# A change to a kernel

A Trainium2 kernel in raw Bass. Each change is traced through the code before it is run; then its result is given, and at the end why.

## The inputs

The reference program's inputs, by name, type and shape:

~~~text
x: float32 [8, 96, 56, 56]
L0_conv_w_qkv: float32 [288, 96]
L0_conv_b_qkv: float32 [288]
L0_conv_w_dm: float32 [49, 64, 7, 7]
L0_conv_b_dm: float32 [49]
L0_conv_bias_table: float32 [49, 3]
L0_conv_w_proj: float32 [96, 96]
L0_conv_b_proj: float32 [96]
L1_conv_Wv: float32 [96, 96]
L1_conv_bv: float32 [96]
L1_conv_Wf: float32 [96, 96]
L1_conv_bf: float32 [96]
L1_conv_W1: float32 [96, 96]
L1_conv_b1: float32 [96]
L1_conv_Wc: float32 [24, 24]
L1_conv_bc: float32 [24]
L1_conv_W2: float32 [96, 96]
L1_conv_b2: float32 [96]
L1_conv_sim_alpha: float32 []
L1_conv_sim_beta: float32 []
L2_attn_w1: float32 [192, 96]
L2_attn_bn1_gamma: float32 [192]
L2_attn_bn1_beta: float32 [192]
L2_attn_bn1_mean: float32 [192]
L2_attn_bn1_var: float32 [192]
L2_attn_r: float32 [192, 192]
L2_attn_i: float32 [192, 192]
L2_attn_rb: float32 [192]
L2_attn_ib: float32 [192]
L2_attn_w2: float32 [96, 192]
L2_attn_bn2_gamma: float32 [96]
L2_attn_bn2_beta: float32 [96]
L2_attn_bn2_mean: float32 [96]
L2_attn_bn2_var: float32 [96]
L2_ffn_W1: float32 [384, 96]
L2_ffn_b1: float32 [384]
L2_ffn_W2: float32 [96, 384]
L2_ffn_b2: float32 [96]
L3_attn_Wqkv: float32 [96, 288]
L3_attn_bqkv: float32 [288]
L3_attn_Wff: float32 [96, 96]
L3_attn_bff: float32 [96]
L3_ffn_W1: float32 [384, 96]
L3_ffn_b1: float32 [384]
L3_ffn_W2: float32 [96, 384]
L3_ffn_b2: float32 [96]
~~~

## The kernel

This version passes the check below. Parts that the changes do not touch are left out, as marked.

~~~python
from contextlib import ExitStack
import concourse.bass as bass
import numpy as np
from concourse import mybir
F32 = mybir.dt.float32
F32R = mybir.dt.float32r
F16 = mybir.dt.float16
F8 = mybir.dt.float8e5
ACT = mybir.ActivationFunctionType
ALU = mybir.AluOpType
AX = mybir.AxisListType
B, C, H, W = 8, 96, 56, 56
T = H * W
TP = T + 8 * W
CH = 8 * W
NCH = T // CH
B_RUN = B
STAGE = 9
PR = 2 * W
NPR = T // PR
BANKS = 8
EPS_GN, EPS_LN = 1e-5, 1e-5
NH, HD, WIN = 3, 32, 7
TAPS = WIN * WIN
PAD = WIN // 2
MC = 7
NT = NPR + PAD
NJ = 4
QC = NPR // 2
DY = WIN + 1
PAD_STEPS = 3
YB = 14
NYB = H // YB
RUN = YB * DY
XB = 8
DXP = WIN + 2 * (XB - 1)
G, GC, M, N1 = 16, 24, 4, T // 4
J = 7
NP = N1 // J
# ... lines 40 to 48 left out
def window_rows(y0):
    out = []
    for p in range(max(0, -((4 - y0) // 2)), min(NPR - 1, (y0 + 9) // 2) + 1):
        lo, hi = max(y0, 2 * p - PAD), min(y0 + 6, 2 * p + PAD + 1)
        if lo <= hi:
            out.append((p, lo, hi))
    return out
class Banks:
    def __init__(self, keys):
        self.at = {k: (i % BANKS, i // BANKS) for i, k in enumerate(keys)}
        assert len(self.at) == len(keys)
    def __getitem__(self, key):
        return self.at[key]
# ... lines 62 to 65 left out
def make_waits(s, banks):
    def take(pe, key):
        bank, turn = banks[key]
        if turn:
            pe.wait_ge(s.bank_read[bank], turn)
    def full(eng, key):
        bank, turn = banks[key]
        eng.wait_ge(s.bank_full[bank], turn + 1)
    def moved(eng, key):
        bank, turn = banks[key]
        eng.wait_ge(s.bank_read[bank], turn + 1)
    def ps(key):
        return s.psum[:, banks[key][0], :]
    def filled(key):
        return s.bank_full[banks[key][0]]
    def emptied(key):
        return s.bank_read[banks[key][0]]
    return take, full, moved, ps, filled, emptied
def chain(eng, sem):
    n = [0]
    def link(ins):
        n[0] += 1
        ins.then_inc(sem, 1)
        eng.wait_ge(sem, n[0])
    return link
def group_norm_vector(nc, s, dve, link, full, ps, emptied, paired=False):
# ... lines 92 to 97 left out
        last = nc.vector.bn_stats(t[0:C, 16 + 6 * c:22 + 6 * c], source[0:C, c * CH:(c + 1) * CH])
    link(last)
    link(nc.vector.bn_aggr(t[0:C, 0:2], t[0:C, 16:16 + 6 * NCH]))
    nc.vector.tensor_copy(t[0:C, 2:3], t[0:C, 0:1])
    nc.vector.scalar_tensor_tensor(out=t[0:C, 3:4], in0=t[0:C, 0:1], scalar=t[0:C, 0:1], in1=t[0:C, 1:2],
                                   op0=ALU.mult, op1=ALU.add).then_inc(s.gn_moments, 1)
    full(dve, "gn")
    link(nc.vector.tensor_copy(t[0:C, 4:6], ps("gn")[0:C, 0:2]))
    link(nc.vector.scalar_tensor_tensor(out=t[0:C, 6:7], in0=t[0:C, 4:5], scalar=t[0:C, 4:5], in1=t[0:C, 5:6],
                                        op0=ALU.mult, op1=ALU.subtract))
    nc.vector.tensor_scalar(t[0:C, 7:8], t[0:C, 6:7], -1.0, EPS_GN, ALU.mult, ALU.add).then_inc(s.gn_var, 1)
    dve.wait_ge(s.gn_std, 1)
    link(nc.vector.reciprocal(t[0:C, 9:10], t[0:C, 8:9]))
    link(nc.vector.scalar_tensor_tensor(out=t[0:C, 10:11], in0=t[0:C, 4:5], scalar=-1.0, in1=t[0:C, 9:10],
                                        op0=ALU.mult, op1=ALU.mult))
    nc.vector.tensor_copy(t[0:C, 11:12], ps("gn")[0:C, 0:1]).then_inc(emptied("gn"), 1)
    normal, tokens = s.xn[:C, :], s.x[:, :]
    if paired:
        dve.wait_ge(s.x_copied, 1)
        normal = normal.rearrange("c (a x i) -> c a i x", i=2, x=W)
        tokens = tokens.rearrange("c (a i x) -> c a i x", i=2, x=W)
    nc.vector.tensor_scalar(normal, tokens, t[0:C, 9:10], t[0:C, 10:11], ALU.mult,
                            ALU.add).then_inc(s.xn_ready, 1)
def group_norm_tensor(nc, s, pe, take, ps, filled):
    pe.wait_ge(s.gn_moments, 1)
    take(pe, "gn")
    nc.tensor.matmul(ps("gn")[0:C, 0:2], s.k["gn_mean"][:, :], s.small[0:C, 2:4], start=True,
                     stop=True).then_inc(filled("gn"), 1)
def group_norm_scalar(nc, s, act):
# ... lines 127 to 144 stand in the diff
    with ExitStack() as ctx:
        def sb(name, shape, dt=F32):
            return ctx.enter_context(nc.sbuf_tensor(name, shape, dt))
        def sem(name):
            return ctx.enter_context(nc.semaphore(name))
        qk = [sb(f"qk_{n}", [128, NT, W + 2 * PAD], F32R) for n in ("high", "low")]
        logit = sb("logit", [2 * TAPS, QC, 2, W])
        prob = sb("prob", [PR, WIN, NPR, DY])
        vt = sb("vt", [PR, NPR, C])
        band = [sb(f"band{i}", [PR, W, RUN]) for i in range(2)]
        heads = s.xn
# ... lines 156 to 162 stand in the diff
            @block.gpsimd
            def _(pool):
                for i in range(2):
                    nc.gpsimd.memset(qk[i][:].bitcast(F32), 0.0).then_inc(cleared, 1)
                nc.gpsimd.memset(prob[:], 0.0).then_inc(cleared, 1)
                for i in range(2):
                    nc.gpsimd.memset(band[i][:], 0.0).then_inc(cleared, 1)
                pool.wait_ge(cleared, 5)
            @block.sync
# ... lines 172 to 204 stand in the diff
                pe.wait_ge(s.xn_ready, 1)
                for k in range(NPR // 4):
                    take(pe, ("v", k))
                    for i in range(4):
                        p = 4 * k + i
                        last = nc.tensor.matmul(ps(("v", k))[0:PR, i * C:(i + 1) * C],
                                                s.xn[0:C + 1, p * PR:(p + 1) * PR], s.k["wv0"][:, :],
                                                start=True, stop=True)
                    last.then_inc(filled(("v", k)), 1)
                def queries(h):
                    for c in range(4):
                        key = ("qk", h, c)
                        take(pe, key)
                        for par in range(2):
                            last = nc.tensor.matmul(
                                ps(key)[64 * par:64 * par + 64, 0:MC * W], s.k["wqk0"][:, 2 * HD * h:2 * HD * (h + 1)],
# ... lines 221 to 226 stand in the diff
                    for i, (n, w, q) in enumerate(steps):
                        j, dx = n // WIN, n % WIN
                        last = nc.tensor.matmul(ps(key)[0:2 * TAPS, 0:MC * W],
                                                s.wconv[w][:, 2 * TAPS * n:2 * TAPS * (n + 1)],
# ... lines 231 to 249 stand in the diff
                            y0 = YB * yb + 7 * k
                            rows = window_rows(y0)
# ... lines 252 to 258 stand in the diff
                                vt[:, p, HD * h:HD * h + HD], rhs, start=(i == 0), stop=end,
# ... lines 260 to 289 stand in the diff
                            moved(pe, ("av", h, yb, k))
                for c in range(NCH):
                    take(pe, ("proj", c))
                    nc.tensor.matmul(ps(("proj", c))[0:C, 0:CH], s.k["wp0"][:, :], heads[:, c * CH:(c + 1) * CH],
                                     start=True, stop=True).then_inc(filled(("proj", c)), 1)
            def placed(h, c):
                src = ps(("qk", h, c))[:, 0:MC * W].rearrange("p (a w) -> p a w", w=W)
                for first, row in ((0, MC * c + 2), (64, MC * c + 1)):
                    at = (slice(first, first + 64), slice(row, row + MC), slice(PAD, PAD + W))
                    yield src[first:first + 64], qk[0][at], qk[1][at]
            @block.scalar
            def _(act):
                nc.scalar.activation(s.x[:, :], s.xn[0:C, :], ACT.Copy).then_inc(s.x_copied, 1)
                group_norm_scalar(nc, s, act)
                act.wait_ge(cleared, 3)
                def copy(out, in_):
                    return nc.scalar.activation(out, in_, ACT.Copy)
                for k in range(NPR // 4):
                    full(act, ("v", k))
                    copy(vt[:, 4 * k:4 * k + 4, :], ps(("v", k))[0:PR, 0:4 * C].rearrange(
                        "p (i c) -> p i c", c=C)).then_inc(emptied(("v", k)), 1)
                def qk_out(h):
                    for c in range(4):
                        full(act, ("qk", h, c))
                        if h:
                            full(act, ("conv", h - 1, 3))
# ... lines 316 to 348 stand in the diff
                group_norm_vector(nc, s, dve, link, full, ps, emptied, paired=True)
                mx, sm = stat[:, 0, :], stat[:, 1, :]
                def low_out(h):
                    for c in range(4):
                        dve.wait_ge(high_ready, 4 * h + c + 1)
                        for src, high, low in placed(h, c):
                            last = nc.vector.tensor_tensor(low, src, high, ALU.subtract)
                        last.then_inc(emptied(("qk", h, c)), 1)
# ... lines 357 to 388 stand in the diff
    keys += ["centre_rows"] + [("vt", g) for g in range(G // 2)]
    keys += ["score", "square", "feat_centre", "centre3", "centre_cols", "centre_norm", "dot"]
    keys += [("simt", 0), ("simt", 1), "count", "feat_sum"]
    keys += [("spread", j) for j in range(J)] + [("w2", c) for c in range(NCH)]
    return keys
def layer1(nc, s):
    banks = Banks(layer1_products())
    take, full, moved, ps, filled, emptied = make_waits(s, banks)
    k = s.k
    with ExitStack() as ctx:
        def sb(name, shape, dt=F32):
            return ctx.enter_context(nc.sbuf_tensor(name, shape, dt))
        def sem(name):
            return ctx.enter_context(nc.semaphore(name))
        val, feat, xh = sb("val", [C + 1, T]), sb("feat", [C, T]), sb("xh", [C, T])
        valn, featn = sb("valn", [NP, G, J, GC]), sb("featn", [NP, G, J, GC])
        valt = sb("valt", [4 * GC, G, 2, NP])
        pooledx, pooled = sb("pooledx", [C + 1, 4 * M]), sb("pooled", [C, 4 * M])
        pooledm = sb("pooledm", [C, 4, G, M])
        cen2, cen2m = sb("cen2", [GC, G, M]), sb("cen2m", [GC, M, G, M])
        blockd = sb("blockd", [4 * GC, G, 4, M])
        score, scoren = sb("score", [NP, G * J, M]), sb("scoren", [NP, J, G, M])
        stat = sb("stat1", [NP, 4, G * J])
        cen3m, cen3 = sb("cen3m", [G * M, G, GC]), sb("cen3", [G * M, GC])
        cenc, cenq, cens = sb("cenc", [C, 4, M]), sb("cenq", [C, 4, M]), sb("cens", [C, 3, M])
        blockd2 = sb("blockd2", [C, 4, G, M])
        sim = score
        mask, simm = sb("mask", [NP, J * G, M]), sb("simm", [NP, J * G, M])
        simt = valt[0:G * M, 0:J, 0, :]
        featc, counts = sb("featc", [G * M, GC]), sb("counts", [G * M, 2])
        val_stored, feat_stored, valn_loaded = sem("val_stored"), sem("feat_stored"), sem("valn_loaded")
        featn_loaded, pooled_ready, score_shifted = sem("featn_loaded"), sem("pooled_ready"), sem("score_shifted")
        score_exp, score_ready, cen2_ready = sem("score_exp"), sem("score_ready"), sem("cen2_ready")
        cen3_ready, cen_sq_ready, cen_root = sem("cen3_ready"), sem("cen_sq_ready"), sem("cen_root")
        blockd2_ready, xsq_ready, dot_ready = sem("blockd2_ready"), sem("xsq_ready"), sem("dot_ready")
        sim_ready, mask_ready, out_ready = sem("sim_ready"), sem("mask_ready"), sem("out_ready")
        spread_stored, spread_loaded, ones_set = sem("spread_stored"), sem("spread_loaded"), sem("ones_set")
# ... lines 426 to 428 left out
        def by_position(dram):
            return bass.AP(dram.tensor, dram.offset, [(J * GC, NP), (N1 * GC, G), (1, J * GC)])
        def positions(tile, q, j):
            a = tile[0:C, q * N1 + j:q * N1 + j + 1]
            return bass.AP(a.tensor, a.offset, [a.ap[0], (J, NP)])
        with nc.Block(no_gpsimd_drain=True) as block:
# ... lines 435 to 459 left out
            def _(pe):
# ... lines 461 to 491 left out
                for g2 in range(G // 2):
                    take(pe, ("vt", g2))
                    for i in range(4):
                        g, half = 2 * g2 + i // 2, i % 2
                        n = (4 - half) * GC
                        src = valn[:, g, 4 * half:4 * half + 4 - half, :].rearrange("p j c -> p (j c)")
                        last = nc.tensor.transpose(ps(("vt", g2))[0:n, i * NP:(i + 1) * NP], src,
                                                   k["ident"][0:NP, 0:NP])
# ... lines 500 to 504 left out
                for g in range(G):
                    for half in range(2):
                        n = 4 - half
                        o = (g * J + 4 * half) * M
                        last = nc.tensor.matmul(ps("score")[0:NP, o:o + n * M], valt[0:n * GC, g, half, :],
# ... lines 510 to 521 left out
                for u in range(3):
                    for half in range(2):
                        last = nc.tensor.matmul(ps("feat_centre")[0:G * M, 8 * u:8 * u + 8],
                                                k["sel_back"][:, (3 * half + u) * G * M:(3 * half + u + 1) * G * M],
                                                pooled[:, 8 * half:8 * half + 8], start=(half == 0),
                                                stop=(half == 1))
# ... lines 528 to 538 left out
                for half in range(2):
                    for u in range(3):
                        last = nc.tensor.matmul(ps("centre_cols")[0:C, 8 * half:8 * half + 8],
                                                k["sel_cols"][:, (3 * half + u) * C:(3 * half + u + 1) * C],
# ... lines 543 to 560 left out
                for t in range(2):
                    take(pe, ("simt", t))
                    for i, j in enumerate(range(4 * t, min(J, 4 * t + 4))):
                        last = nc.tensor.transpose(ps(("simt", t))[0:G * M, i * NP:(i + 1) * NP],
                                                   simm[:, j * G:(j + 1) * G, :].rearrange("p g m -> p (g m)"),
                                                   k["ident"][0:NP, 0:NP])
# ... lines 567 to 594 left out
            def _(act):
# ... lines 596 to 602 left out
                nc.scalar.activation(cen2[:, :, :].rearrange("p g m -> p (g m)"),
                                     ps("conv_centre")[0:GC, 0:G * M], ACT.Identity, bias=k["bc1"][:, :],
# ... lines 605 to 611 left out
                for g2 in range(G // 2):
                    full(act, ("vt", g2))
                    src = ps(("vt", g2))[:, 0:4 * NP].rearrange("p (g h n) -> p g h n", g=2, h=2)
                    nc.scalar.activation(valt[:, 2 * g2:2 * g2 + 2, 0, :], src[0:4 * GC, :, 0, :], ACT.Copy)
                    nc.scalar.activation(valt[0:3 * GC, 2 * g2:2 * g2 + 2, 1, :], src[0:3 * GC, :, 1, :],
                                         ACT.Copy).then_inc(emptied(("vt", g2)), 1)
                act.wait_ge(score_shifted, 1)
                nc.scalar.activation(score[:, :, :], score[:, :, :], ACT.Exp).then_inc(score_exp, 1)
# ... lines 620 to 626 left out
                nc.scalar.activation(sim[:, :, :], sim[:, :, :], ACT.Sigmoid, bias=k["beta"][0:NP, :],
# ... lines 628 to 636 left out
            def _(dve):
# ... lines 638 to 640 left out
                nc.vector.tensor_reduce(pooledx[:, :].rearrange("p (u v) -> p u v", v=2),
                                        s.xn[:, :].rearrange("p (u a v w) -> p u v a w", u=8, v=2, w=14),
                                        AX.XY, ALU.add).then_inc(pooled_ready, 1)
                full(dve, "pool_xh")
                nc.vector.tensor_tensor(pooledm[:, :, :, :],
                                        ps("pool_xh")[0:C, 0:4 * M].rearrange("p (q m) -> p q m", m=M).unsqueeze(
                                            2).broadcast_to([C, 4, G, M]),
                                        k["in_group"][:, :].unsqueeze(1).unsqueeze(3).broadcast_to([C, 4, G, M]),
                                        ALU.mult).then_inc(emptied("pool_xh"), 1)
# ... lines 650 to 657 left out
                nc.vector.tensor_tensor(
                    cen2m[:, :, :, :], cen2[:, :, :].rearrange("p g m -> p m g").unsqueeze(3).broadcast_to(
                        [GC, M, G, M]),
                    k["row_of"][:, :].unsqueeze(1).unsqueeze(2).broadcast_to([GC, M, G, M]),
                    ALU.mult).then_inc(cen2_ready, 1)
                full(dve, "centre_rows")
                nc.vector.tensor_tensor(
                    blockd[:, :, :, :], ps("centre_rows")[0:4 * GC, 0:G * M].rearrange(
                        "p (g m) -> p g m", m=M).unsqueeze(2).broadcast_to([4 * GC, G, 4, M]),
                    k["same_j"][:, :].unsqueeze(1).unsqueeze(3).broadcast_to([4 * GC, G, 4, M]),
                    ALU.mult).then_inc(emptied("centre_rows"), 1)
                full(dve, "score")
                src = ps("score")[0:NP, 0:G * J * M].rearrange("p (n m) -> p n m", m=M)
                link(nc.vector.tensor_reduce(stat[:, 1, :], src, AX.X, ALU.max))
# ... lines 672 to 679 left out
                nc.vector.tensor_tensor(
# ... lines 681 to 683 left out
                    ALU.mult).then_inc(score_ready, 1)
                full(dve, "feat_centre")
                nc.vector.tensor_scalar(featc[:, :], ps("feat_centre")[0:G * M, 0:GC], 4.0 / N1, None,
                                        ALU.mult).then_inc(emptied("feat_centre"), 1)
                full(dve, "centre3")
                own = k["own_group"][:, :].unsqueeze(2).broadcast_to([G * M, G, GC])
                nc.vector.tensor_tensor(cen3m[:, :, :], ps("centre3")[0:G * M, 0:G * GC].rearrange(
                    "p (g c) -> p g c", c=GC), own, ALU.mult).then_inc(emptied("centre3"), 1)
                moved(dve, "centre3")
                nc.vector.tensor_reduce(cen3[:, :], cen3m[:, :, :].rearrange("p g c -> p c g"), AX.X,
                                        ALU.add).then_inc(cen3_ready, 1)
# ... lines 695 to 699 left out
                nc.vector.tensor_reduce(cens[:, 0, :], cenq[:, :, :].rearrange("p q m -> p m q"), AX.X,
                                        ALU.add).then_inc(cen_sq_ready, 1)
# ... lines 702 to 706 left out
                nc.vector.tensor_tensor(blockd2[:, :, :, :], cenc[:, :, :].unsqueeze(2).broadcast_to([C, 4, G, M]),
                                        k["in_group"][:, :].unsqueeze(1).unsqueeze(3).broadcast_to([C, 4, G, M]),
                                        ALU.mult).then_inc(blockd2_ready, 1)
# ... lines 710 to 729 left out
                nc.vector.tensor_tensor(simm[:, :, :], sim[:, :, :], mask[:, :, :], ALU.mult).then_inc(
                    mask_ready, 1)
                full(dve, "count")
                nc.vector.tensor_scalar(counts[:, 0:1], ps("count")[0:G * M, 0:1], 1.0, None,
                                        ALU.add).then_inc(emptied("count"), 1)
# ... lines 735 to 738 left out
                nc.vector.tensor_tensor(cen3m[:, :, :], ps("feat_sum")[0:G * M, 0:G * GC].rearrange(
                    "p (g c) -> p g c", c=GC), featc[:, :].unsqueeze(1).broadcast_to([G * M, G, GC]),
                    ALU.add).then_inc(emptied("feat_sum"), 1)
                moved(dve, "feat_sum")
                nc.vector.scalar_tensor_tensor(out=cen3m[:, :, :], in0=cen3m[:, :, :], scalar=counts[:, 1:2],
                                               in1=own, op0=ALU.mult, op1=ALU.mult).then_inc(out_ready, 1)
# ... lines 745 to 748 left out
                for c in range(NCH):
                    full(dve, ("w2", c))
                    nc.vector.tensor_tensor(s.x[:, c * CH:(c + 1) * CH], s.x[:, c * CH:(c + 1) * CH],
                                            ps(("w2", c))[0:C, 0:CH], ALU.add).then_inc(emptied(("w2", c)), 1)
# ... lines 753 to 764 left out
        last = nc.tensor.matmul(ps("var")[0:PR, t:t + 1], s.square[:, t * PR:(t + 1) * PR],
                                s.k["mean_all"][:, 0:1], start=True, stop=True)
# ... lines 767 to 779 left out
def layer_norm_scalar(nc, s, act, full, moved, ps, emptied):
# ... lines 781 to 785 left out
    nc.scalar.activation(s.rstd[:, 0:NPR], ps("var")[0:PR, 0:NPR], ACT.Sqrt,
                         bias=s.k["eps"][0:PR, :]).then_inc(emptied("var"), 1)
def layer_norm_vector(nc, s, dve, full, moved, ps, emptied, out, **to_out):
    for c in range(NCH):
        full(dve, ("mean", c))
        nc.vector.tensor_tensor(s.xn[0:C, c * CH:(c + 1) * CH], s.x[:, c * CH:(c + 1) * CH],
                                ps(("mean", c))[0:C, 0:CH], ALU.subtract).then_inc(emptied(("mean", c)), 1)
    moved(dve, "var")
    nc.vector.reciprocal(s.rstd[:, NPR:2 * NPR], s.rstd[:, 0:NPR]).then_inc(s.rstd_ready, 1)
# ... lines 795 to 803 left out
def filter_products():
    keys = layer_norm_products() + [("rstd", c) for c in range(NCH)]
# ... lines 806 to 815 left out
    last = [[("inv2", n, i) for i in range(2)] for n in range(NC2)]
# ... lines 817 to 820 left out
def filter_layer(nc, s):
    banks = Banks(filter_products())
    take, full, moved, ps, filled, emptied = make_waits(s, banks)
    k = s.k
    R = 2
    with ExitStack() as ctx:
        def sb(name, shape, dt=F32):
            return ctx.enter_context(nc.sbuf_tensor(name, shape, dt))
        def sem(name):
            return ctx.enter_context(nc.semaphore(name))
# ... lines 831 to 837 left out
        gaps_clear, impulse = sem("gaps_clear"), sem("impulse")
        second_copy = sem("second_copy")
        rowf_stored = [sem(f"rowf_stored{i}") for i in range(R)]
        colin_loaded = [sem(f"colin_loaded{i}") for i in range(R)]
        colout_stored = [sem(f"colout_stored{i}") for i in range(R)]
        rowin_loaded = [sem(f"rowin_loaded{i}") for i in range(R)]
# ... lines 844 to 847 left out
        with nc.Block(no_gpsimd_drain=True) as block:
# ... lines 849 to 858 left out
            def _(sp):
# ... lines 860 to 867 left out
                for n in range(NC2):
                    if n >= R:
                        full(sp, ("dft2", n - R, 3))
                    for part in range(2):
                        sp.dma_start(colin[n % R][part * RI:part * RI + W, :, :],
                                     corner(s.turn_dram[0], part, n)).then_inc(colin_loaded[n % R], 16)
            @block.tensor
            def _(pe):
                rstd = layer_norm_tensor(nc, s, pe, take, full, moved, ps, filled)
# ... lines 877 to 891 left out
                def dft1(n):
# ... lines 893 to 896 left out
                    src = hid[n % R][:].rearrange("p n h -> p (n h)")
# ... lines 898 to 919 left out
                def inv2(n):
                    pe.wait_ge(rowin_loaded[n % R], 32 * (n // R + 1))
                    for half in range(2):
# ... lines 923 to 927 left out
                        last.then_inc(filled(("inv2", n, half)), 1)
# ... lines 929 to 953 left out
            def _(act):
# ... lines 955 to 982 left out
                def load(n):
                    if n >= R:
                        full(act, ("inv2", n - R, 1))
                    for part in range(2):
                        act.dma_start(rowin[n % R][part * RI:part * RI + W, :, :],
                                      corner(s.turn_dram[1], part, n)).then_inc(rowin_loaded[n % R], 16)
# ... lines 989 to 999 left out
            def _(dve):
# ... lines 1001 to 1003 left out
                for n in range(NC2):
                    for i in range(4):
# ... lines 1006 to 1009 left out
                        nc.vector.scalar_tensor_tensor(
# ... lines 1011 to 1013 left out
                            op1=ALU.mult).then_inc(emptied(key), 1)
                    if n == 0:
                        moved(dve, ("up", 0, 0))
                        nc.vector.tensor_tensor(hid[0][:, 0, :], hid[0][:, 0, :], k["impulse"][:, :],
                                                ALU.add).then_inc(impulse, 1)
# ... lines 1019 to 1027 left out
                for n in range(NC2):
# ... lines 1029 to 1035 left out
                    nc.vector.scalar_tensor_tensor(
                        out=xcols, in0=ps(("down", n))[0:C, 0:NB2 * W].rearrange("c (x y) -> c x y", y=W),
                        scalar=k["shift2"][:, 0:1], in1=xcols, op0=ALU.add, op1=ALU.add).then_inc(
                            emptied(("down", n)), 1)
        clear(nc, s, local)
def ffn_products():
    keys = layer_norm_products() + [("rstd", c) for c in range(3)]
# ... lines 1043 to 1050 left out
def ffn(nc, s, layer, image=None, x_in=None, x_out=None):
    banks = Banks(ffn_products())
    take, full, moved, ps, filled, emptied = make_waits(s, banks)
    w1, w2 = s.quantised[layer]
    b1, b2 = s.k[f"fb1_{layer}"], s.k[f"fb2_{layer}"]
    with ExitStack() as ctx:
        def sb(name, shape, dt=F32):
            return ctx.enter_context(nc.sbuf_tensor(f"{name}_f{layer}", shape, dt))
        def sem(name):
            return ctx.enter_context(nc.semaphore(f"{name}_f{layer}"))
# ... lines 1061 to 1067 left out
        act1_ready, out2_ready, added = sem("act1_ready"), sem("out2_ready"), sem("added")
        hq_pool, hq_act, hq_dve = sem("hq_pool"), sem("hq_act"), sem("hq_dve")
        on_pool, on_act, on_dve = slice(0, 1), 1, 2
        with nc.Block(no_gpsimd_drain=True) as block:
# ... lines 1072 to 1093 left out
            def _(pe):
                rstd = layer_norm_tensor(nc, s, pe, take, full, moved, ps, filled)
# ... lines 1096 to 1146 left out
            def _(dve):
                normal = layer_norm_vector(nc, s, dve, full, moved, ps, emptied, xq, saturate=False)
                def bias1(c):
                    for i in range(NFT):
# ... lines 1151 to 1154 left out
                        nc.vector.tensor_scalar(act1[c % 2][:, i, :], sum1[c % 2][:, i, :], b1[:, i:i + 1], 0.0,
                                                ALU.add, ALU.max).then_inc(act1_ready, 1)
# ... lines 1157 to 1159 left out
                for c in range(NCH + 1):
# ... lines 1161 to 1170 left out
                    if c:
# ... lines 1172 to 1175 left out
                        nc.vector.tensor_scalar(out2[d % 2][:, :], sum2[d % 2][:, :], b2[:, 0:1], None,
                                                ALU.add).then_inc(out2_ready, 1)
                        dve.wait_ge(out2_ready, d + 1)
                        nc.vector.tensor_tensor(s.x[:, d * CH:(d + 1) * CH], s.x[:, d * CH:(d + 1) * CH],
                                                out2[d % 2][:, :], ALU.add).then_inc(added, 1)
        clear(nc, s, [act1_ready, hq_pool, hq_act, hq_dve, out2_ready, added])
def linear_products():
    keys = layer_norm_products() + [("rstd", 0), ("rstd", 1)]
# ... lines 1184 to 1186 left out
def linear_attention(nc, s):
    banks = Banks(linear_products())
    take, full, moved, ps, filled, emptied = make_waits(s, banks)
    k = s.k
    with ExitStack() as ctx:
# ... lines 1192 to 1197 left out
        with nc.Block(no_gpsimd_drain=True) as block:
            @block.tensor
            def _(pe):
                rstd = layer_norm_tensor(nc, s, pe, take, full, moved, ps, filled)
# ... lines 1202 to 1236 left out
            def _(act):
                layer_norm_scalar(nc, s, act, full, moved, ps, emptied)
                for c in range(NCH):
                    full(act, ("xt", c))
                    nc.scalar.activation(xt[:, 4 * c:4 * c + 4, :].rearrange("p t c -> p (t c)"),
                                         ps(("xt", c))[0:PR, 0:4 * (C + 1)], ACT.Copy).then_inc(
                                             emptied(("xt", c)), 1)
            @block.vector
            def _(dve):
# ... lines 1246 to 1248 left out
                def out(key, rows, tile):
                    full(dve, key)
                    nc.vector.tensor_copy(tile, ps(key)[0:rows, 0:tile.shape[1]]).then_inc(emptied(key), 1)
# ... lines 1252 to 1254 left out
                nc.vector.scalar_tensor_tensor(out=kv[:, :], in0=ps("kv")[0:C, 0:C], scalar=float(DA) ** -0.5,
                                               in1=k["own_head"][:, :], op0=ALU.mult, op1=ALU.mult).then_inc(
# ... lines 1257 to 1259 left out
                nc.vector.tensor_tensor(allw[:, :], ps("all")[0:C + 1, 0:C], k["bff3"][:, :],
                                        ALU.add).then_inc(emptied("all"), 1)
                for c in range(NCH):
                    full(dve, ("attend", c))
                    nc.vector.tensor_tensor(s.x[:, c * CH:(c + 1) * CH], s.x[:, c * CH:(c + 1) * CH],
                                            ps(("attend", c))[0:C, 0:CH], ALU.add).then_inc(
# ... lines 1266 to 1298 left out
def program(nc, x_in, x_out, consts, upto=9):
    s = Shared()
    with ExitStack() as ctx:
        def sb(name, shape, dt=F32):
            return ctx.enter_context(nc.sbuf_tensor(name, shape, dt))
        def sem(name):
            return ctx.enter_context(nc.semaphore(name))
# ... lines 1306 to 1309 left out
        s.pad_dram = [nc.dram_tensor(f"pad{i}", [W, DXP, 2 * H * DY], F32).ap() for i in range(2)]
        s.bank_full = [sem(f"bank_full{i}") for i in range(BANKS)]
        s.bank_read = [sem(f"bank_read{i}") for i in range(BANKS)]
        s.x_loaded, s.x_stored, s.xn_ready = sem("x_loaded"), sem("x_stored"), sem("xn_ready")
        s.x_copied = sem("x_copied")
        s.gn_moments, s.gn_var, s.gn_std = sem("gn_moments"), sem("gn_var"), sem("gn_std")
        s.dve_step = sem("dve_step")
        s.squared, s.rstd_ready = sem("squared"), sem("rstd_ready")
# ... lines 1318 to 1321 left out
        const_loaded, zeroed = sem("const_loaded"), sem("zeroed")
        s.pads_cleared, s.twists_loaded = sem("pads_cleared"), sem("twists_loaded")
# ... lines 1324 to 1340 left out
def clear(nc, s, local):
    nums = sorted(x.num for x in [*s.common, *local])
    first = nums[0]
    for a, b in zip(nums, nums[1:] + [nums[-1] + 2]):
        if b != a + 1:
            nc.gpsimd.sem_clear(range(first, a + 1))
            first = b
    nc.all_engine_barrier()
def prepare(nc, s, x_in, consts, zeros, const_loaded, zeroed):
    k = s.k
    with ExitStack() as ctx:
# ... lines 1352 to 1356 left out
        with nc.Block(no_gpsimd_drain=True) as block:
            @block.sync
            def _(sp):
# ... lines 1360 to 1365 left out
                for pad in s.pad_dram:
                    for i in range(PAD_STEPS):
                        n = DXP // PAD_STEPS * 2 * H * DY
                        a = zeros[:, :]
                        sp.dma_start(bass.AP(pad.tensor, pad.offset + i * n,
                                             [(DXP * 2 * H * DY, W), (RUN, n // RUN), (1, RUN)]),
                                     bass.AP(a.tensor, a.offset, [a.ap[0], (0, n // RUN), (1, RUN)])).then_inc(
# ... lines 1373 to 1389 left out
            def _(dve):
# ... lines 1391 to 1397 left out
                nc.vector.tensor_tensor(k["bias0"][:, :], k["bias0"][:, :], k["bias0b"][:, :], ALU.add)
# ... lines 1399 to 1411 left out
                nc.vector.tensor_scalar(tmp2[:, 2 * C:2 * C + 1], f["bn2"][:, 3:4], EPS_LN, None,
                                        ALU.add).then_inc(var_ready, 1)
# ... lines 1414 to 1435 left out
def layout(x, w):
# ... lines 1437 to 1454 left out
    out["bias0"] = np.tile(a["L0_conv_b_dm"][:, None], (2, NH))
# ... lines 1456 to 1539 left out
~~~

## The check

Each version is built for the chip and then run in the instruction-level simulator with its race detector on. The run must end, and the outputs must be finite and agree with the reference within bounds. A version can fail by a data race, a semaphore race, a deadlock, NaN or inf, wrong values, a read of memory that it has not written, or a refusal by the build. The simulator fills memory that was never written with NaN and refuses most reads of bytes that still belong to an earlier tile.

## Change 1, to the kernel above

~~~diff
--- before.py
+++ after.py
@@ -127,18 +127,27 @@
     act.wait_ge(s.gn_var, 1)
     nc.scalar.activation(s.small[0:C, 8:9], s.small[0:C, 7:8], ACT.Sqrt).then_inc(s.gn_std, 1)
 TRG = [(0, 4), (4, 3), (7, 4), (11, 3)]
+STEPS = 2
+SQ = QC // STEPS
+def blocks(step):
+    return [step, step + 2]
+def layer0_order():
+    conv = [[("convolve", h, c) for c in (0, 2, 1, 3)] for h in range(NH)]
+    turn = [[("turn", h, i) for i in range(STEPS)] for h in range(NH)]
+    gather = [[("gather", h, i) for i in range(STEPS)] for h in range(NH)]
+    order = [("queries", 0)]
+    order += [*conv[0][0:3], turn[0][0], conv[0][3], ("queries", 1), turn[0][1]]
+    order += [*conv[1][0:3], turn[1][0], conv[1][3], ("queries", 2), gather[0][0], turn[1][1]]
+    order += [conv[2][0], gather[0][1], conv[2][1], gather[1][0], turn[2][0], conv[2][2], gather[1][1], conv[2][3]]
+    return order + [turn[2][1], gather[2][0], gather[2][1]]
 def layer0_products():
-    keys = ["gn"] + [("v", k) for k in range(NPR // 4)] + [("qk", 0, c) for c in range(4)]
-    for h in range(NH):
-        keys += [("conv", h, 0), ("conv", h, 2), ("conv", h, 1), ("tr", h, 0), ("tr", h, 1), ("conv", h, 3)]
-        if h + 1 < NH:
-            keys += [("qk", h + 1, c) for c in range(4)]
-        if h:
-            keys += [("av", h - 1, yb, k) for yb in range(NYB) for k in range(2)]
-        keys += [("tr", h, 2), ("tr", h, 3)]
-    keys += [("av", NH - 1, yb, k) for yb in range(NYB) for k in range(2)]
-    keys += [("proj", c) for c in range(NCH)]
-    return keys
+    keys = ["gn"] + [("v", k) for k in range(NPR // 4)]
+    for stage, h, *at in layer0_order():
+        keys += {"queries": lambda: [("qk", h, c) for c in range(4)],
+                 "convolve": lambda: [("conv", h, at[0])],
+                 "turn": lambda: [("tr", h, 2 * at[0]), ("tr", h, 2 * at[0] + 1)],
+                 "gather": lambda: [("av", h, yb, k) for yb in blocks(at[0]) for k in range(2)]}[stage]()
+    return keys + [("proj", c) for c in range(NCH)]
 def layer0(nc, s):
     banks = Banks(layer0_products())
     take, full, moved, ps, filled, emptied = make_waits(s, banks)
@@ -156,7 +165,7 @@
         stat = sb("stat", [PR, 2, NPR])
         cleared, exp_ready = sem("cleared"), sem("exp_ready")
         high_ready = sem("high_ready")
-        prob_ready, prob_stored = sem("prob_ready"), sem("prob_stored")
+        prob_ready, prob_stored = sem("prob_ready"), [sem(f"prob_stored{i}") for i in range(STEPS)]
         band_ready = [sem(f"band_ready{i}") for i in range(2)]
         xrows = s.xn[:, 0:T].rearrange("c (a x i) -> c a i x", i=2, x=W)
         with nc.Block(no_gpsimd_drain=True) as block:
@@ -172,33 +181,32 @@
             def _(sp):
                 sp.wait_ge(s.pads_cleared, 16 * 2 * PAD_STEPS)
                 for h in range(NH):
-                    pad = s.pad_dram[h % 2]
-                    sp.wait_ge(prob_ready, h + 1)
-                    if h >= 2:
-                        for i in range(2):
-                            sp.wait_ge(band_ready[i], 16 * (W // XB) * 2 * (h - 1))
-                    for hi in range(2):
-                        for half in range(2):
-                            dst = bass.AP(pad.tensor, pad.offset + (2 * (XB - 1) + hi) * H * DY
-                                          + half * QC * 2 * DY + 1 - hi,
-                                          [(DXP * 2 * H * DY, W), (2 * H * DY, WIN), (1, NPR * DY - 1 + hi)])
-                            src = prob[half * W:(half + 1) * W, :, :, :].rearrange("x d y e -> x d (y e)")
-                            sp.dma_start(dst, src[:, :, 0:NPR * DY - 1 + hi]).then_inc(prob_stored, 16)
-                    sp.wait_ge(prob_stored, 64 * (h + 1))
-                    for yb in range(NYB):
-                        n = h * NYB + yb
-                        if n == 0:
+                    for step in range(STEPS):
+                        pad = s.pad_dram[h % 2]
+                        sp.wait_ge(prob_ready, STEPS * h + step + 1)
+                        for hi in range(2):
+                            for half in range(2):
+                                n = 2 * SQ * DY - 1 + hi
+                                dst = bass.AP(pad.tensor, pad.offset + (2 * (XB - 1) + hi) * H * DY
+                                              + (half * QC + step * SQ) * 2 * DY + 1 - hi,
+                                              [(DXP * 2 * H * DY, W), (2 * H * DY, WIN), (1, n)])
+                                src = prob[half * W:(half + 1) * W, :, 2 * SQ * step:2 * SQ * (step + 1), :]
+                                sp.dma_start(dst, src.rearrange("x d y e -> x d (y e)")[:, :, 0:n]).then_inc(
+                                    prob_stored[step], 16)
+                        sp.wait_ge(prob_stored[step], 64 * (h + 1))
+                        if h == 0 and step == 0:
                             sp.wait_ge(cleared, 5)
-                        if n >= 2:
-                            full(sp, ("av", (n - 2) // NYB, (n - 2) % NYB, 1))
-                        for xb in range(W // XB):
-                            lo_x, hi_x = max(0, XB * xb - PAD), min(W, XB * xb + XB + PAD)
-                            src = bass.AP(pad.tensor,
-                                          pad.offset + XB * xb * DXP * 2 * H * DY
-                                          + (lo_x - XB * xb + PAD + XB - 1) * 2 * H * DY + yb * RUN,
-                                          [(H * DY, 2 * (hi_x - lo_x)), ((DXP - 1) * 2 * H * DY, XB), (1, RUN)])
-                            dst = band[n % 2][2 * lo_x:2 * hi_x, XB * xb:XB * (xb + 1), :]
-                            sp.dma_start(dst, src).then_inc(band_ready[n % 2], 16)
+                        for j, yb in enumerate(blocks(step)):
+                            if h or step:
+                                full(sp, ("av", h if step else h - 1, blocks(1 - step)[j], 1))
+                            for xb in range(W // XB):
+                                lo_x, hi_x = max(0, XB * xb - PAD), min(W, XB * xb + XB + PAD)
+                                src = bass.AP(pad.tensor,
+                                              pad.offset + XB * xb * DXP * 2 * H * DY
+                                              + (lo_x - XB * xb + PAD + XB - 1) * 2 * H * DY + yb * RUN,
+                                              [(H * DY, 2 * (hi_x - lo_x)), ((DXP - 1) * 2 * H * DY, XB), (1, RUN)])
+                                dst = band[j][2 * lo_x:2 * hi_x, XB * xb:XB * (xb + 1), :]
+                                sp.dma_start(dst, src).then_inc(band_ready[j], 16)
             @block.tensor
             def _(pe):
                 group_norm_tensor(nc, s, pe, take, ps, filled)
@@ -221,6 +229,9 @@
                                 xrows[:, MC * c:MC * (c + 1), 1 - par, :], start=True, stop=True)
                         last.then_inc(filled(key), 1)
                 def convolve(h, c):
+                    if c == 0:
+                        for i in range(4):
+                            moved(pe, ("qk", h, i))
                     key = ("conv", h, c)
                     take(pe, key)
                     steps = [(n, w, q) for n in range(NJ * WIN) for w, q in ((0, 0), (0, 1), (1, 0))]
@@ -231,19 +242,24 @@
                                                 qk[q][:, MC * c + j:MC * c + j + MC, dx:dx + W],
                                                 start=(i == 0), stop=(i == len(steps) - 1))
                     last.then_inc(filled(key), 1)
-                def turn(h, g):
-                    key = ("tr", h, g)
-                    take(pe, key)
-                    q0, n = TRG[g]
-                    for i in range(n):
-                        last = nc.tensor.transpose(ps(key)[0:PR, i * 2 * TAPS:(i + 1) * 2 * TAPS],
-                                                   logit[:, q0 + i, :, :].rearrange("t a w -> t (a w)"),
-                                                   s.k["ident"][0:2 * TAPS, 0:2 * TAPS])
-                    last.then_inc(filled(key), 1)
-                def gather(h):
-                    for yb in range(NYB):
-                        n = h * NYB + yb
-                        pe.wait_ge(band_ready[n % 2], 16 * (W // XB) * (n // 2 + 1))
+                def turn(h, step):
+                    for c in (step, step + 2):
+                        moved(pe, ("conv", h, c))
+                    for g in (2 * step, 2 * step + 1):
+                        key = ("tr", h, g)
+                        take(pe, key)
+                        q0, n = TRG[g]
+                        for i in range(n):
+                            last = nc.tensor.transpose(ps(key)[0:PR, i * 2 * TAPS:(i + 1) * 2 * TAPS],
+                                                       logit[:, q0 + i, :, :].rearrange("t a w -> t (a w)"),
+                                                       s.k["ident"][0:2 * TAPS, 0:2 * TAPS])
+                        last.then_inc(filled(key), 1)
+                def gather(h, step):
+                    if h == 0 and step == 0:
+                        for k in range(NPR // 4):
+                            moved(pe, ("v", k))
+                    for j, yb in enumerate(blocks(step)):
+                        pe.wait_ge(band_ready[j], 16 * (W // XB) * (STEPS * h + step + 1))
                         steps = []
                         for k in range(2):
                             take(pe, ("av", h, yb, k))
@@ -252,7 +268,7 @@
                             steps += [(i, k, y0, i == len(rows) - 1, *row) for i, row in enumerate(rows)]
                         for i, k, y0, end, p, lo, hi in sorted(steps):
                             first = 4 + WIN * (lo - YB * yb) + 2 * p - YB * yb
-                            a = band[n % 2][:, 0, 0:1]
+                            a = band[j][:, 0, 0:1]
                             rhs = bass.AP(a.tensor, a.offset + first, [a.ap[0], (WIN, hi - lo + 1), (RUN, W)])
                             last = nc.tensor.matmul(
                                 ps(("av", h, yb, k))[HD * k:HD * k + HD, (lo - y0) * W:(hi + 1 - y0) * W],
@@ -260,30 +276,9 @@
                                 skip_group_check=True)
                             if end:
                                 last.then_inc(filled(("av", h, yb, k)), 1)
-                queries(0)
-                for h in range(NH):
-                    for c in range(4):
-                        moved(pe, ("qk", h, c))
-                    convolve(h, 0)
-                    convolve(h, 2)
-                    convolve(h, 1)
-                    moved(pe, ("conv", h, 0))
-                    moved(pe, ("conv", h, 2))
-                    turn(h, 0)
-                    turn(h, 1)
-                    convolve(h, 3)
-                    if h + 1 < NH:
-                        queries(h + 1)
-                    if h == 1:
-                        for k in range(NPR // 4):
-                            moved(pe, ("v", k))
-                    if h:
-                        gather(h - 1)
-                    moved(pe, ("conv", h, 1))
-                    moved(pe, ("conv", h, 3))
-                    turn(h, 2)
-                    turn(h, 3)
-                gather(NH - 1)
+                run = {"queries": queries, "convolve": convolve, "turn": turn, "gather": gather}
+                for stage, *at in layer0_order():
+                    run[stage](*at)
                 for h in range(NH):
                     for yb in range(NYB):
                         for k in range(2):
@@ -316,33 +311,36 @@
                         for src, high, low in placed(h, c):
                             last = copy(high, src)
                         last.then_inc(high_ready, 1)
-                def gather_out(h):
-                    for yb in range(NYB):
+                def gather_out(h, step):
+                    for yb in blocks(step):
                         for k in range(2):
                             key = ("av", h, yb, k)
                             full(act, key)
                             y0 = YB * yb + 7 * k
                             copy(heads[HD * h:HD * h + HD, y0 * W:(y0 + 7) * W],
                                  ps(key)[HD * k:HD * k + HD, 0:7 * W]).then_inc(emptied(key), 1)
-                qk_out(0)
-                for h in range(NH):
-                    for c in (0, 2, 1, 3):
-                        full(act, ("conv", h, c))
-                        if h:
-                            full(act, ("tr", h - 1, 3))
-                        nc.scalar.activation(
-                            logit[:, (c % 2) * MC:(c % 2) * MC + MC, c // 2, :],
-                            ps(("conv", h, c))[0:2 * TAPS, 0:MC * W].rearrange("p (a w) -> p a w", w=W),
-                            ACT.Identity, bias=s.k["bias0"][:, h:h + 1]).then_inc(emptied(("conv", h, c)), 1)
-                    if h + 1 < NH:
-                        qk_out(h + 1)
+                def logits_out(h, c):
+                    full(act, ("conv", h, c))
                     if h:
-                        gather_out(h - 1)
-                    for g in range(4):
+                        full(act, ("tr", h - 1, 1 if c % 2 == 0 else 3))
+                    nc.scalar.activation(
+                        logit[:, (c % 2) * MC:(c % 2) * MC + MC, c // 2, :],
+                        ps(("conv", h, c))[0:2 * TAPS, 0:MC * W].rearrange("p (a w) -> p a w", w=W),
+                        ACT.Identity, bias=s.k["bias0"][:, h:h + 1]).then_inc(emptied(("conv", h, c)), 1)
+                def exponential(h, step):
+                    for g in (2 * step, 2 * step + 1):
                         moved(act, ("tr", h, g))
-                    nc.scalar.activation(prob[:, :, :, 0:WIN], prob[:, :, :, 0:WIN],
-                                         ACT.Exp).then_inc(exp_ready, 1)
-                gather_out(NH - 1)
+                    part = prob[:, :, 2 * SQ * step:2 * SQ * (step + 1), 0:WIN]
+                    nc.scalar.activation(part, part, ACT.Exp).then_inc(exp_ready, 1)
+                for stage, h, *at in layer0_order():
+                    if stage == "queries":
+                        qk_out(h)
+                    elif stage == "convolve":
+                        logits_out(h, *at)
+                    elif stage == "gather":
+                        gather_out(h, *at)
+                    elif stage == "turn":
+                        exponential(h, *at)
             @block.vector
             def _(dve):
                 link = chain(dve, s.dve_step)
@@ -357,32 +355,37 @@
                 dve.wait_ge(cleared, 2)
                 low_out(0)
                 for h in range(NH):
-                    for g, (q0, n) in enumerate(TRG):
-                        if g == 2 and h + 1 < NH:
+                    for step in range(STEPS):
+                        if step == 1 and h + 1 < NH:
                             low_out(h + 1)
-                        key = ("tr", h, g)
-                        full(dve, key)
-                        src = ps(key)[0:PR, 0:2 * TAPS * n].rearrange("p (y t) -> p y t", t=TAPS)
-                        link(nc.vector.tensor_reduce(mx[:, 2 * q0:2 * (q0 + n)], src, AX.X, ALU.max))
-                        if g == 0:
-                            dve.wait_ge(prob_stored, 64 * h) if h else dve.wait_ge(cleared, 3)
-                        nc.vector.tensor_tensor(
-                            prob[:, :, 2 * q0:2 * (q0 + n), 0:WIN].rearrange("p d y e -> p y e d"),
-                            src.rearrange("p y (e d) -> p y e d", d=WIN),
-                            mx[:, 2 * q0:2 * (q0 + n)].unsqueeze(2).unsqueeze(3).broadcast_to([PR, 2 * n, WIN, WIN]),
-                            ALU.subtract).then_inc(emptied(key), 1)
-                    dve.wait_ge(exp_ready, h + 1)
-                    link(nc.vector.tensor_reduce(sm, prob[:, :, :, :].rearrange("p d y e -> p y d e"),
-                                                 AX.XY, ALU.add))
-                    link(nc.vector.reciprocal(sm, sm))
-                    live = prob[:, :, :, 0:WIN]
-                    nc.vector.tensor_tensor(live, live, sm.unsqueeze(1).unsqueeze(3).broadcast_to(
-                        [PR, WIN, NPR, WIN]), ALU.mult).then_inc(prob_ready, 1)
+                        if h:
+                            dve.wait_ge(prob_stored[step], 64 * h)
+                        else:
+                            dve.wait_ge(cleared, 3)
+                        for g in (2 * step, 2 * step + 1):
+                            q0, n = TRG[g]
+                            key = ("tr", h, g)
+                            full(dve, key)
+                            src = ps(key)[0:PR, 0:2 * TAPS * n].rearrange("p (y t) -> p y t", t=TAPS)
+                            link(nc.vector.tensor_reduce(mx[:, 2 * q0:2 * (q0 + n)], src, AX.X, ALU.max))
+                            nc.vector.tensor_tensor(
+                                prob[:, :, 2 * q0:2 * (q0 + n), 0:WIN].rearrange("p d y e -> p y e d"),
+                                src.rearrange("p y (e d) -> p y e d", d=WIN),
+                                mx[:, 2 * q0:2 * (q0 + n)].unsqueeze(2).unsqueeze(3).broadcast_to(
+                                    [PR, 2 * n, WIN, WIN]), ALU.subtract).then_inc(emptied(key), 1)
+                        dve.wait_ge(exp_ready, STEPS * h + step + 1)
+                        rows = slice(2 * SQ * step, 2 * SQ * (step + 1))
+                        live = prob[:, :, rows, 0:WIN]
+                        link(nc.vector.tensor_reduce(sm[:, rows], live.rearrange("p d y e -> p y e d"),
+                                                     AX.XY, ALU.add))
+                        link(nc.vector.reciprocal(sm[:, rows], sm[:, rows]))
+                        nc.vector.tensor_tensor(live, live, sm[:, rows].unsqueeze(1).unsqueeze(3).broadcast_to(
+                            [PR, WIN, 2 * SQ, WIN]), ALU.mult).then_inc(prob_ready, 1)
                 for c in range(NCH):
                     full(dve, ("proj", c))
                     nc.vector.tensor_tensor(s.x[:, c * CH:(c + 1) * CH], s.x[:, c * CH:(c + 1) * CH],
                                             ps(("proj", c))[0:C, 0:CH], ALU.add).then_inc(emptied(("proj", c)), 1)
-        clear(nc, s, [cleared, exp_ready, high_ready, prob_ready, prob_stored, *band_ready])
+        clear(nc, s, [cleared, exp_ready, high_ready, prob_ready, *prob_stored, *band_ready])
 def layer1_products():
     keys = ["gn"] + [("val", c) for c in range(NCH)] + ["pool_xh", "pool_feat"]
     keys += [("feat", c) for c in range(NCH)] + ["conv_centre"] + [("xh", c) for c in range(NCH)]
~~~

### Trace

1. The diff in order.
 - `layer0_order`, `blocks`, `SQ = 7`: a new PSUM key order.
 - `prob_stored`: now two semaphores.
 - Sync: stores and band loads per half step. The two `band_ready` waits for h >= 2 are gone, and band index `n % 2` becomes `j`.
 - PE: `convolve`, `turn` and `gather` take their waits inside, and gather runs by step.
 - ACT: `exponential` and `gather_out` are per step; `logits_out` is per conv chunk c.
 - DVE: max, subtract, sum and scale are per step over `prob`, `mx` and `sm` slices.
 - `clear`: the list now holds both `prob_stored` semaphores.

2. Does a step hold the right rows? Step 0 has q 0..6 from `TRG[0]`, `TRG[1]`, so y = 0..13 in each half, which is image rows 0..13 and 28..41. `blocks(0) = [0, 2]` with `YB = 14` covers the same rows. Logits for q 0..6 come from conv c = 0 and 2, and `for c in (step, step + 2)` waits for both. Step 1 likewise uses c = 1, 3 and blocks 1, 3. This agrees.

3. The PE order is q0, conv0 c0, c2, c1, turn00, c3, q1, turn01, conv1 c0, c2, c1, turn10, c3, q2, gather00, turn11, conv2 c0, gather01, conv2 c2, gather10, turn20, conv2 c1, gather11, conv2 c3, turn21, gather20, gather21. The bank keys come from the same list, so bank turns match the stage order. Logit overwrite: `full(act, ("tr", h - 1, 1 if c % 2 == 0 else 3))` covers the transposes that read that half. Matmuls start and complete in program order according to the Trainium skill's TensorE page, so group 1 also covers group 0.

4. Pad store. For `hi = 0`, n = 111, and the destination covers offsets 1..111 in step 0 and 113..223 in step 1. The old single store ran 1..223. Is offset 112 now wrong? Its old source was flat index 111, y = 13, e = 7, a column cleared by the memset and never written afterwards. The pad was cleared too, waited by `pads_cleared`, so it is zero either way. For `hi = 1`, 112 elements cover 0..111 and 112..223. This is sound.

5. `prob` reuse. Each (h, step) issues 4 stores, 64 counts, on `prob_stored[step]`. DVE waits 64*h before writing that half again: 64 for h = 1, 128 for h = 2. Sync waits `64 * (h + 1)` before the band loads read the pad. The counts match. The sum over `live` leaves out the zero column, with the same value.

6. Removed waits on pad reuse. At h = 2 the stores rewrite `pad_dram[0]`; were the h = 0 loads finished? At (1,0) Sync waits `full(sp, ("av", 0, 1, 1))` and `("av", 0, 3, 1)`. PE could fill those only after `band_ready[j] >= 16*7*2 = 224`, and each band semaphore has then received both h = 0 loads in full. The pad is free.

7. Can the program stall? gather00 needs loads (0,0), which wait on prob_ready 1 and `cleared`. gather01 needs loads (0,1), which wait on gather00. Loads (1,0) wait on gather01, and gather10 follows it. DVE (2,0) needs `prob_stored[0] = 128`, the (1,0) store, issued after Sync has seen gather00; turn20 stands later on PE. DVE (2,1) needs the (1,1) store, issued after (1,0) loads and so after gather01. `low_out(h+1)` sits between DVE steps 0 and 1, as q(h+1) does on PE. No cycle appears.

8. heads alias `s.xn`. `gather_out(0, 0)` comes after `queries(2)` in the PE order, and its `full` implies those matmuls have finished reading. The v matmuls are earlier still. The alias is safe.

9. Band reuse. Before Sync overwrites `band[j]` it waits only for k = 1 of the block previously in it: `full(sp, ("av", h if step else h - 1, blocks(1 - step)[j], 1))`. Does k = 1 finish last? The matmuls run in `sorted(steps)`, by i and then k, so the longer list ends last.
 - yb 0: y0 = 0 gives p 0..4, 5 rows; y0 = 7 gives p 2..8, 7 rows. k = 1 is last.
 - yb 1: p 5..11 and p 9..15, 7 and 7. k = 1 is last.
 - yb 2: p 12..18 and p 16..22, 7 and 7. k = 1 is last.
 - yb 3: y0 = 42 gives p 19..25, 7 rows. For y0 = 49, `-((4-49)//2) = 23` and the upper end is min(27, 29) = 27, 5 rows.
 For yb 3 the order ends (4,0), (4,1) with end, (5,0), (6,0). The k = 1 increment fires with two k = 0 matmuls left, both reading `band[1]`.

10. Is that window closed by another wait? Block 3 is `blocks(1)[1]`, so it sits in `band[1]`, and the next writer is the (h+1, 0) load with j = 1, yb = 2. For h+1 = 1, Sync has passed `prob_ready >= 3`, the `prob_stored[0]` wait of 128, and `full` for ("av", 0, 1, 1) and ("av", 0, 3, 1). prob_ready 3 depends on turn(1,0), which stands before gather(0,1) on PE, so it says nothing about gather(0,1). The j = 0 full concerns block 1, earlier in the same gather. The old order had gather(h-1) before turn(h, 2), and Sync waited for whole-head `prob_ready` h+1, which needed turn(h, 3); that closed the same gap. In the new code it is open.

11. Do the bytes overlap? The two late matmuls use p = 24 and 25 with `rhs` over `a.ap[0]`, all 112 partitions, and `(RUN, W)`, every x column. For p = 24, lo = 45, hi = 48, so first = 4 + 7*3 + 6 = 31 and the offsets are 31, 38, 45, 52 inside each 112-long run. The load writes complete runs, `XB * xb:XB * (xb + 1), :`, in bands of partitions. They share bytes, a write after read with no order. The same happens at (2,0): `prob_ready >= 5` needs turn20, and gather11 stands after it.

12. Remaining places. `gather_out` waits for each k separately, so its reads are covered. `band_ready` thresholds of 112*(2h+step+1) match 7 loads per slot. `mx` and `sm` slices have separate rows, linked on DVE. New slices keep legal start partitions 0, and shapes agree at [112, 7, 14, 7].

13. Forecast: no hang and no wrong count shows. The Sync load into `band[1]` at (1,0) is unordered against the last two k = 0 matmuls of block 3, head 0, whatever the timing. A detector that follows orderings should report it there first. The DMA's latency may let the values come out right, but it orders nothing.

Verdict before the run: it fails with a data race (chance of passing: 9 in 100).

### Result

The version failed with a data race.

~~~text
RaceCondition: Single-core race (core 0)
WRITE(band1) without proper synchronization with prior op READ(band1) which is PE instruction #888, but this WRITE is only synchronized with PE instructions through #887. The current op is SDMA packets on HWDGE queue of SP (qSPDynamicHW) engines 0,1,2,3,4,5,6,7,8,9,10 (#107 on engine 0).
Prior Instruction I-1329 :  PE Matmult out=[dt.float32@psum_set+1704:[[4096, 32], [1, 224]]] in=[dt.float32@band1_set+31:[[6272, 112], [7, 4], [112, 56]], dt.float32@vt_set+2304:[[2688, 112], [1, 32]]] start_tensor_calc=False stop_tensor_calc=False tile_size=(128, 32) tile_position=(0, 0) 
Current Instruction I-297 :  SP DMACopy wait:S[bank_full4]>=6 out=[dt.float32@band1_set:[[6272, 22], [112, 8], [1, 112]]] in=[dt.float32@pad1_set+9184:[[448, 22], [17920, 8], [1, 112]]] queue=qSPDynamicHW mode=Copy oob_is_err=True cce_op=AluOpType.bypass single_packet=False ant_dge_precooked=True  update:S[band_ready1]+=16
~~~

## Trying a fix

Steps 9 to 11 found it. PE #888 is the p = 24, k = 0 matmul on `band1`; #887 is the k = 1 end that `bank_full4` >= 6 counts. The `pad1` DMA is load (1,0), yb = 2, xb = 0. Both k must be awaited; k = 0 fills bank 3.

~~~diff
--- before.py
+++ after.py
@@ -199,5 +199,6 @@
                         for j, yb in enumerate(blocks(step)):
                             if h or step:
-                                full(sp, ("av", h if step else h - 1, blocks(1 - step)[j], 1))
+                                for k in range(2):
+                                    full(sp, ("av", h if step else h - 1, blocks(1 - step)[j], k))
                             for xb in range(W // XB):
                                 lo_x, hi_x = max(0, XB * xb - PAD), min(W, XB * xb + XB + PAD)
~~~

Waiting for both k covers each block's last matmul, whichever list is longer, at every band reuse. For block 3 of head 0 the added wait is `bank_full3` >= 6 (key 43). PE issues both increments in the same gather, before anything that needs the new load, so no cycle arises. Counts and space stay as they were. What remains is a later fault hidden by the early stop; the order, pad reuse and bank turns recount cleanly. Chance of passing: 92 in 100.

The patched version passed the check.

The pass confirms that the added k = 0 wait orders the reported reads, and the check found no second fault behind them; the patched version was not run on a chip. It cures the fault. "Both k must be awaited" is too strong: k = 1 ends last in blocks 0 to 2, k = 0 in block 3, so naming that k would do. Only the load's overlap with the block's last two matmuls is given up.

## Why change 1 failed

The rule, from the Trainium skill's architecture overview, is that unsynchronised access to the same memory is a real hazard. In the passing kernel the wait for `prob_ready` at h + 1, which needed `turn(h, 3)` after `gather(h - 1)` on PE, covered the short k = 1 wait. On a chip nothing in the failing code orders this DMA either; its first-byte latency may hide the gap, but no run shown measured whether the values come out wrong.

The trace in hindsight. The forecast was right. Step 9 decided it, by counting 7 rows against 5 at yb = 3; steps 10 and 11 found no other wait and the shared bytes. Step 11's same overlap at (2,0) was not reached in the failing version; the added wait covers it too. The patched version's pass is consistent with the closes in steps 4 to 8.

To carry over. When a change splits a stage and moves its consumer later in an engine's order, recheck each buffer-reuse wait: if it names one of several interleaved accumulation groups, count the groups' lengths at the edge blocks to see which reads last, and list the wider waits that had covered it.
